# A change to a kernel

A Trainium2 kernel in raw Bass. Each change is traced through the code before it is run; then its result is given, and at the end why.

## The inputs

From the reference program:

~~~python
kernel_name = 'mk_gnn_preln_d4_gnn_r16_819a9d'
~~~

The reference program's inputs, by name, type and shape:

~~~text
x: float32 [6250, 96]
src: int32 [100000]
dst: int32 [100000]
edge_attr_32: float32 [100000, 32]
edge_type_8: int32 [100000]
L0_gnn_We: float32 [32, 96]
L0_gnn_be: float32 [96]
L0_gnn_W1: float32 [96, 96]
L0_gnn_b1: float32 [96]
L0_gnn_W2: float32 [96, 96]
L0_gnn_b2: float32 [96]
L0_gnn_gamma: float32 [96]
L0_gnn_beta: float32 [96]
L1_gnn_t_emb: float32 [1, 384]
L1_gnn_W1: float32 [96, 96]
L1_gnn_b1: float32 [96]
L1_gnn_W2: float32 [96, 96]
L1_gnn_b2: float32 [96]
L1_gnn_We: float32 [384, 96]
L1_gnn_be: float32 [96]
L2_gnn_weights: float32 [2, 8, 8, 12, 12]
L2_gnn_loop_w: float32 [2, 96, 96]
L2_gnn_bias: float32 [2, 96]
~~~

## The kernel

This version passes the check below. Parts that the changes do not touch are left out, as marked.

~~~python
import concourse.bass as bass
from concourse import mybir
from contextlib import ExitStack
F32, I32 = mybir.dt.float32, mybir.dt.int32
F16, F8, U8 = mybir.dt.float16, mybir.dt.float8e4, mybir.dt.uint8
ALU, ACT = mybir.AluOpType, mybir.ActivationFunctionType
X = mybir.AxisListType.X
P = 128
N, D, E = 6250, 96, 100000
NB = -(-N // P)
LAST = N - (NB - 1) * P
W = NB * D
ED = 32
RELS, BASES = 8, 8
SUB = D // BASES
T_DIM = 384
STEPS = 10
# ... lines 18 to 21 left out
ECP = EC + 1
CH = 71
NCH = EC // CH
assert NCH * CH == EC and NCH % 2 == 1
GT = 8
SLOTS = 4
# ... lines 28 to 33 stand in the diff
BANK = 512
CB = BANK // D
# ... lines 36 to 42 left out
SB = 7
SG = NB // SB
assert SG * SB == NB and SG == 7
GC = SB * P
PG = 2
HALF = GC // 2
PC = PG * GC
RING = 4
MOST = 16
ZS = 64.0
class Count:
    def __init__(self, sem):
        self.sem, self.value, self.kept = sem, 0, []
# ... lines 56 to 58 left out
    def enter(self, i, per):
        self.kept.append((self.value, per))
        self.value = self.value + i * per
        self.at = self.value
    def leave(self, trips):
        before, per = self.kept.pop()
        self.value = before + per * trips
def build(nc, x, src, dst, edge_attr_32, edge_type_8, L0_gnn_We, L0_gnn_be, L0_gnn_W1, L0_gnn_b1,
# ... lines 67 to 69 left out
    with ctx:
        ctx.enter_context(nc.allow_non_contiguous_dma("small weights, transposed on the way"))
        def sb(name, shape, dt=F32):
            return ctx.enter_context(nc.sbuf_tensor(name, shape, dt))
        def sem(name):
            return ctx.enter_context(nc.semaphore(name))
# ... lines 76 to 81 left out
        counts = nc.dram_tensor("edge_counts", (SG, P, NB * GC), U8).ap()
# ... lines 83 to 86 left out
        acc = sb("edge_sums", [P, W])
        tab = sb("own_term", [P, W])
        hT_whole = sb("h_transposed", [P, NB * P])
        hT = hT_whole[0:D, :]
        tile_rows = sb("table_rows_of_tiles", [P, 2 * T], I32)
        row_src, row_rel = tile_rows[:, 0:T], tile_rows[:, T:2 * T]
# ... lines 93 to 100 stand in the diff
        drow = sb("edge_target_row", [P, ECP], I32)
        sloc = sb("edge_source_place", [P, ECP])
        def work(k, dt=F32):
            whole, k = (tab, k) if k < 6 else (hT_whole, k)
            lo = k * ECP if k < 6 else 2 * CH * ED + (k - 6) * ECP
# ... lines 106 to 113 left out
        rows = sb("rows", [P, SLOTS, GT * D])
        flat = rows[:, :, :].rearrange("p s w -> p (s w)")
        low, high = flat[:, 0:ECP].bitcast(I32), flat[:, ECP:2 * ECP].bitcast(I32)
        onehot = sb("onehot", [P, 2, GT * P])
# ... lines 118 to 124 left out
        def bytes_of(a, lo, n, dt):
            size = 2 if dt == F16 else 1 if dt == F8 else 4
# ... lines 127 to 142 stand in the diff
        z = tab[:, :].bitcast(F16).rearrange("p (b f) -> p b f", f=2 * D)
# ... lines 144 to 146 left out
        ones = sb("ones", [P, P])
        before = sb("before", [P, P])
# ... lines 149 to 178 left out
        deg = {"dst": sb("deg_dst", [P, NB]), "src": sb("deg_src", [P, NB])}
# ... lines 180 to 188 left out
        hist_room = onehot[:, :, :].rearrange("p s w -> p (s w)").bitcast(mybir.dt.bfloat16)
        oh_loc = hist_room[:, 0:2 * HC * P].rearrange("p (s c n) -> p s c n", s=2, c=HC)
        oh_blk = hist_room[:, 2 * HC * P:2 * HC * (P + NB)].rearrange("p (s c b) -> p s c b", s=2, c=HC)
        blk_no = flat[:, 2 * ECP + T:2 * ECP + T + HC * NB]
        place_no = sb("place_no", [P, P], F16)
        zero_oh = sb("zero_oh", [P, P], F16)
        minus = sb("minus_16", [P, 1])
        most = sb("most", [P, 1])
        flag = sb("flag", [1, 1], I32)
        f1 = sb("L3_factor", [P, NB])
        f2 = sb("L3_last_factor", [P, NB])
# ... lines 200 to 205 stand in the diff
        weights_in = sem("weights_in")
# ... lines 207 to 226 left out
        hist_ready = sem("hist_ready")
# ... lines 228 to 241 stand in the diff
        counts_in = [sem(f"counts_in{i}") for i in range(SG)]
# ... lines 243 to 251 left out
        rec_arrived = [sem(f"rec_arrived{i}") for i in range(SLOTS)]
        rec_free = sem("rec_free")
# ... lines 254 to 260 stand in the diff
        eaw_ready = sem("eaw_ready")
        pre_ready = sem("pre_ready")
        msg_ready = sem("msg_ready")
        pool_begun = sem("pool_begun")
        sums_begun = sem("sums_begun")
        table_ready = sem("table_ready")
        table_out = sem("table_out")
        std_in = sem("std_in")
        std_out = sem("std_out")
# ... lines 270 to 297 left out
        def blocks(a, q=None, n=CB):
            v = a[:, :].rearrange("p (b f) -> p b f", f=D)
            return v if q is None else v[:, q * n:min(NB, (q + 1) * n), :]
        def by_node(s, lo=0, hi=NB):
# ... lines 302 to 311 stand in the diff
        @block.sync
        def _(sp):
# ... lines 314 to 317 left out
            sp.dma_start(blocks(xs)[:, 0:NB - 1, :], x[0:(NB - 1) * P, :].rearrange("(b p) f -> p b f", p=P)).then_inc(x_in, 16)
            sp.dma_start(blocks(xs)[0:LAST, NB - 1, :], x[(NB - 1) * P:N, :]).then_inc(x_in, 16)
# ... lines 320 to 325 left out
            for l in range(2):
                for b in range(BASES):
                    to = rw[l][b * SUB:(b + 1) * SUB, :].rearrange("i (r c) -> i r c", r=RELS)[:, :, b * SUB:(b + 1) * SUB]
# ... lines 329 to 354 left out
            for i in range(2):
                sp.wait_ge(scattered[i], 16 * CH * ((NCH + 1 - i) // 2))
            sp.wait_ge(last_scattered, 16)
            with sp.Fori(0, ROUNDS) as it:
                for g in range(SLOTS):
                    sp.wait_ge(rec_free, it * SLOTS + g + 1)
                    sp.dma_start(rec_in[:, g, :, :].rearrange("p t w -> p (t w)"),
                                 rec_dst_rows[:, bass.ds((it * SLOTS + g) * (GT * RW), GT * RW)]).then_inc(rec_arrived[g], 16)
# ... lines 363 to 369 stand in the diff
                sp.wait_ge(table_ready, 2 + k)
# ... lines 371 to 409 left out
        def _(pool):
            made = 0
# ... lines 412 to 433 left out
            at = bass.IndirectOffsetOnAxis
# ... lines 435 to 448 left out
            def gather(g, source, index, width=D):
                for j in range(GT):
                    pool.indirect_dma_start(out=rows[:, g, j * D:(j + 1) * D], out_offset=None, in_=source,
                                            in_offset=at(ap=index(g, j), axis=0)).then_inc(gathered[g], 16)
            pool.wait_ge(table_out, 16)
# ... lines 454 to 460 stand in the diff
                           allow_small_or_imprecise_dtypes=True).then_inc(col_no_made, 1)
            def gather_all(source, first):
                with pool.Fori(0, ROUNDS) as it:
                    for g in range(SLOTS):
                        pool.wait_ge(idx_in[g], (first - ROUNDS + it + 1) * 16)
# ... lines 466 to 495 left out
        def _(act):
# ... lines 497 to 528 left out
            with act.Fori(0, ROUNDS) as it:
                for g in range(SLOTS):
                    G = it * SLOTS + g
                    act.wait_ge(rec_arrived[g], 16 * (it + 1))
                    t0 = G * GT
# ... lines 534 to 566 left out
            nc.scalar.activation(t_sig[:, :], t_row[:, :], ACT.Sigmoid).then_inc(t_act, 1)
# ... lines 568 to 610 stand in the diff
            for l, site in enumerate(("L2a", "L2b")):
                keep_transposed(3 + l)
                for b in range(NB):
                    act.wait_ge(rel_ps[l], b + 1)
                    if b >= 2:
# ... lines 616 to 622 stand in the diff
            with act.If(over_most == 0):
                act.sem_inc(bank_free, SB)
                with act.Fori(0, STEPS) as k:
                    with act.Fori(0, SG) as g:
                        n = k * SG + g
                        act.wait_ge(sums_used, n + 1)
                        for j in range(SB):
                            act.wait_ge(bank_done, n * SB + SB + j + 1)
                            nc.scalar.copy(sums[:, j, :], banks[j][:, 0:2 * D]).then_inc(bank_free, 1)
            with act.Else():
                def put_src(slot, at_col, waits):
# ... lines 634 to 637 left out
                    nc.scalar.copy(stage_pos[:, slot, :], pos_src[:, bass.ds(at_col, CH)]).then_inc(s_staged, 1)
# ... lines 639 to 641 left out
                with act.Fori(0, (NCH - 3) // 2) as i:
                    for slot in range(2):
                        put_src(slot, (2 * i + 2 + slot) * CH, (i + 1) * (16 * CH))
                put_src(0, (NCH - 1) * CH, 16 * CH * ((NCH - 1) // 2))
# ... lines 646 to 654 stand in the diff
                nc.tensor.matmul(pbank[0][:, 0:NB], ones[:, :], cnt[:, :], start=True, stop=True)
                nc.tensor.matmul(pbank[1][:, 0:NB], before[:, :], cnt[:, :], start=True, stop=True)
                nc.tensor.matmul(tbank[0][0:NB, 0:1], cnt[:, :], ones[:, 0:1], start=True, stop=True).then_inc(tot_ready, 1)
# ... lines 658 to 660 left out
                for half in range(2):
                    last = nc.tensor.matmul(part[half][0:1, 0:T // 2], ones[0:NB, 0:1],
                                            tile_ge[:, half * (T // 2):(half + 1) * (T // 2)], start=True, stop=True)
                last.then_inc(off_ready, 1)
            for k in range(2):
                hist = pbank[k][:, 0:NB]
                def count(slot, number, columns, start=False, stop=False):
                    pe.wait_ge(hist_ready, number)
                    for c in range(columns):
                        last = nc.tensor.matmul(hist, oh_loc[:, slot, c, :], oh_blk[:, slot, c, :],
                                                start=start and c == 0, stop=stop)
                    last.then_inc(hist_used, 1)
                count(0, (HS + 1) * k + 1, HC, start=True)
                with pe.Fori(0, HS // 2) as i:
# ... lines 675 to 690 stand in the diff
                    pe.wait_ge(ea_packed, G + 1)
                    for half in range(2):
                        pe.wait_ge(eaT_sb, 2 * G + half + 1)
                        nc.tensor.transpose(tbank[0][:, 0:P], ea_flat[:, half * P:(half + 1) * P],
                                            ident[:, :]).then_inc(eaT_ps, 1)
                        pe.wait_ge(eaT_sb, 2 * G + half + 2)
                        pe.wait_ge(pre_ready, G + 1)
# ... lines 698 to 704 stand in the diff
                    if q >= 2:
                        pe.wait_ge(hT_sb[n], q - 1)
                    for b in range(4 * q, min(NB, 4 * q + 4)):
                        last = nc.tensor.transpose(tbank[q % 2][0:D, (b - 4 * q) * P:(b - 4 * q + 1) * P],
                                                   a[:, b * D:(b + 1) * D], ident[:, :])
                    last.then_inc(hT_ps[n], 1)
# ... lines 711 to 720 left out
            for q in range(NQ):
# ... lines 722 to 724 left out
                for b in range(CB * q, min(NB, CB * q + CB)):
                    last = nc.tensor.transpose(pbank[q % 2][:, (b - CB * q) * D:(b - CB * q + 1) * D],
# ... lines 727 to 729 left out
            for c in range(3):
                last = nc.tensor.matmul(pbank[0][:, 0:D], t_rep[:, c, :], we1[:, c, :], start=(c == 0), stop=(c == 2))
            last.then_inc(t_ps, 1)
            def project(n, w_, tn):
                for q in range(NQ):
# ... lines 735 to 737 left out
                    for b in range(CB * q, min(NB, CB * q + CB)):
# ... lines 739 to 779 stand in the diff
                pe.wait_ge(proj_used[2 + l], NQ)
                for b in range(NB):
# ... lines 782 to 785 left out
                    for half in range(2):
                        last = nc.tensor.matmul(pair[half][:, 0:4 * D], hT[:, b * P:(b + 1) * P],
                                                rw[l][:, half * 4 * D:(half + 1) * 4 * D], start=True, stop=True)
# ... lines 789 to 797 stand in the diff
                pe.sem_inc(slot_free, SG - 1)
                pe.sem_inc(bank_done, SB)
                with pe.Fori(0, STEPS) as k:
                    with pe.Fori(0, SG) as g:
                        n = k * SG + g
                        for c in range(SG):
                            pe.wait_ge(z_ready, k * SG + c + 1)
                            pe.wait_ge(counts_in[c], (n + 1) * 16)
                            for j in range(SB):
# ... lines 807 to 810 left out
                                for i in range(SB):
                                    last = nc.tensor.matmul(banks[j][:, 0:2 * D],
# ... lines 813 to 815 left out
                                if c == SG - 1:
                                    last.then_inc(bank_done, 1)
                            if c < SG - 1:
# ... lines 819 to 825 stand in the diff
            def then(ins):
                chain.step(ins)
                dve.wait_ge(chain.sem, chain.value)
            V = nc.vector
            V.memset(xs[:, (NB - 1) * D:W], 0.0)
            V.memset(we_diag[:, :], 0.0)
            V.memset(zero_oh[:, :], 0.0)
            V.memset(minus[:, :], -float(MOST))
            V.memset(over[:, :], 0.0)
            V.memset(rw[0][:, :], 0.0)
# ... lines 836 to 842 stand in the diff
                    V.bn_stats(stats[:, b, :], xs[:, b * D:(b + 1) * D]).then_inc(dve_step, 1)
                chain.value = chain.value + NB
                dve.wait_ge(dve_step, chain.value)
# ... lines 846 to 848 left out
                dve.wait_ge(dve_step, chain.value)
                V.tensor_scalar(rstd[:, :], mv[:, :, 1], 1e-5, None, ALU.add).then_inc(std_in, 1)
# ... lines 851 to 862 left out
            for key, loc, row in (("src", sloc, srow), ("dst", dloc, drow)):
                then(V.memset(blk[key][:, EC:ECP], 2.0 * NB))
                then(V.memset(loc[:, EC:ECP], 0.0))
                for lo, hi, n in ((0, EC, P), (EC, ECP, ER)):
# ... lines 867 to 871 left out
                    then(V.scalar_tensor_tensor(row[0:n, lo:hi], low[0:n, lo:hi], float(NB), high[0:n, lo:hi],
                                                ALU.mult, ALU.add))
            for lo, hi, n in ((0, EC, P), (EC, ECP, ER)):
# ... lines 875 to 881 stand in the diff
                dve.sem_inc(cnt_ready, 1)
                dve.wait_ge(tot_ready, k + 1)
                then(V.tensor_scalar(totT_i[:, :], tbank[0][0:NB, 0:1], float(P - 1), None, ALU.add))
                then(V.tensor_scalar(totT_i[:, :], totT_i[:, :], 7, None, ALU.logical_shift_right))
                then(V.tensor_scalar(totT[:, :], totT_i[:, :], 1.0, None, ALU.max))
                dve.sem_inc(tilesT_ready, 1)
                then(V.tensor_scalar(tot_i[:, :], pbank[0][:, 0:NB], float(P - 1), None, ALU.add))
                then(V.tensor_scalar(tot_i[:, :], tot_i[:, :], 7, None, ALU.logical_shift_right))
                then(V.tensor_scalar(tot[:, :], tot_i[:, :], 1.0, None, ALU.max))
                then(V.tensor_tensor_scan(ends[:, :], tot[:, :], acc[:, 0:NB], 0.0, ALU.add, ALU.add))
                then(V.tensor_tensor(start[:, :], ends[:, :], tot[:, :], ALU.subtract))
                then(V.scalar_tensor_tensor(start[:, :], start[:, :], float(P), pbank[1][:, 0:NB], ALU.mult, ALU.add))
                then(V.tensor_scalar(start[:, :], start[:, :], -1.0, None, ALU.add))
                dve.wait_ge(endT_ready, k + 1)
                then(V.tensor_copy(endT[:, :], tbank[1][0:NB, 0:1]))
# ... lines 897 to 905 stand in the diff
                    then(V.copy_predicated(pos_f, eq, cum))
                then(V.tensor_copy(low, pos_f))
                then(V.tensor_scalar(high, low, 7, None, ALU.logical_shift_right))
                then(V.tensor_scalar(low, low, P - 1, None, ALU.bitwise_and))
# ... lines 910 to 917 stand in the diff
                        dve.wait_ge(hist_used, used)
# ... lines 919 to 936 left out
            then(V.tensor_copy(deg["dst"][:, :], pbank[0][:, 0:NB]))
            then(V.tensor_copy(deg["src"][:, :], pbank[1][:, 0:NB]))
# ... lines 939 to 972 stand in the diff
                    n = t0 + j + f * T
                    dve.wait_ge(oh_free, n + 1)
                    V.tensor_scalar(cols_oh[j % RING][:, 0:width], col_no[:, 0:width], src_col[:, bass.ds(t0 + j, 1)], None,
# ... lines 976 to 992 stand in the diff
            V.tensor_tensor(h[:, :], h[:, :], acc[:, :], ALU.add).then_inc(hT_in[0], 1)
# ... lines 994 to 998 left out
            dve.wait_ge(dve_step, chain.value)
# ... lines 1000 to 1006 left out
            for q in range(NQ):
# ... lines 1008 to 1010 left out
                V.tensor_tensor(a, a, pbank[q % 2][:, 0:n * D].rearrange("p (b f) -> p b f", f=D), ALU.add).then_inc(back_used, 1)
            dve.wait_ge(back_used, NQ)
# ... lines 1013 to 1027 stand in the diff
            then(V.tensor_copy(w_col, norm2[:, :]))
            then(V.reciprocal(norm2[:, :], norm2[:, :]))
            dve.wait_ge(t_ps, 1)
            then(V.tensor_tensor(t_row[:, :], pbank[0][:, 0:D], be1_row[:, :], ALU.add))
            dve.sem_inc(t_pre, 1)
# ... lines 1033 to 1040 left out
            def projected(n, scale, row):
                for q in range(NQ):
# ... lines 1043 to 1045 left out
                    if scale is not None:
                        V.tensor_tensor(blocks(tab, q), p, by_node(scale, CB * q, CB * q + m), ALU.mult).then_inc(proj_used[n], 1)
                    else:
                        V.tensor_tensor(blocks(tab, q), p, by_feature(row, m), ALU.add).then_inc(proj_used[n], 1)
                dve.wait_ge(proj_used[n], NQ)
# ... lines 1051 to 1058 stand in the diff
                then(V.tensor_tensor(blocks(to), blocks(acc), by_feature(row[:, :], NB), ALU.add))
                dve.sem_inc(silu_in if n else hT_in[2], 1)
# ... lines 1061 to 1065 left out
            for l, site in enumerate(("L2a", "L2b")):
                dve.sem_inc(hT_in[3 + l], 1)
                projected(2 + l, None, bias2[:, l, :])
                for b in range(NB):
                    dve.wait_ge(rel_ps[l], b + 1)
                    if b >= 2:
# ... lines 1072 to 1079 stand in the diff
                    then(V.tensor_scalar(h[:, :], acc[:, :], 0.0, None, ALU.max))
# ... lines 1081 to 1091 stand in the diff
                chain = Count(dense_step)
# ... lines 1093 to 1129 left out
                dve.wait_ge(z_ready, (STEPS + 1) * SG)
                then(V.tensor_tensor(blocks(acc), blocks(acc), by_node(f2), ALU.mult))
                V.tensor_tensor(xs[:, :], xs[:, :], acc[:, :], ALU.add).then_inc(y_ready, 1)
            with dve.Else():
                chain = Count(general_step)
                then(V.tensor_tensor(blocks(tab), blocks(h), by_node(w_col), ALU.mult))
                then(V.tensor_scalar(h[:, :], h[:, :], ALPHA, None, ALU.mult))
                then(V.tensor_scalar(w_row, w_row, BETA, None, ALU.mult))
# ... lines 1138 to 1147 stand in the diff
                    dve.sem_inc(table_ready, 1)
                    chain.leave(STEPS)
                then(V.tensor_scalar(acc[:, :], acc[:, :], 1.0 / THETA, None, ALU.mult))
                V.tensor_tensor(xs[:, :], xs[:, :], acc[:, :], ALU.add).then_inc(y_ready, 1)
# ... lines 1152 to 1169 left out
~~~

## The check

Each version is built for the chip and then run in the instruction-level simulator with its race detector on. The run must end, and the outputs must be finite and agree with the reference within bounds. A version can fail by a data race, a semaphore race, a deadlock, NaN or inf, wrong values, a read of memory that it has not written, or a refusal by the build. The simulator fills memory that was never written with NaN and refuses most reads of bytes that still belong to an earlier tile. The race detector takes semaphore waits and drains, with what follows from them, as order. Queue order serves between TensorE's matmuls and transposes, except in the row-tile case below; on another engine it does not order a compute instruction's write after an earlier compute instruction's read, whatever the distance. It also counts as data races, when nothing orders them, two engines on one PSUM bank and 32-partition quadrant, reads included; two matmuls from different row tiles of one tiling mode into one bank and quadrant; and two Pool instructions in which different Q7 cores both read or both write the same 16 partitions, the cores being counted from each operand's start partition. A wait on an engine's compute instruction covers its earlier compute instructions. Most reads of SBUF or PSUM bytes last written under another tensor's name are refused, padding included.

## Change 1, to the kernel above

~~~diff
--- before.py
+++ after.py
@@ -28,6 +28,7 @@
 T = 832
 assert T >= E // P + NB and T % (GT * SLOTS) == 0
 ROUNDS = T // (GT * SLOTS)
+PADT = GT
 GROUPS = T // GT
 RW = 36
 SW = 2
@@ -93,8 +94,8 @@
         src_col = sb("source_column", [P, T])
         by_src = tile_rows[:, :].rearrange("p (t w) -> p t w", w=SW)
         loc_dst = sb("place_of_target", [P, T])
-        off_dst = sb("block_offset_dst", [1, T], I32)
-        off_src = sb("block_offset_src", [1, T], I32)
+        tiles_dst = sb("block_of_tile_dst", [1, T + 2 * PADT], I32)
+        tiles_src = sb("block_of_tile_src", [1, T + 2 * PADT], I32)
         pos_dst = sb("record_row_dst", [P, ECP], I32)
         pos_src = sb("record_row_src", [P, ECP], I32)
         srow, rrow, dloc = tile_rows[:, 0:ECP], tile_rows[:, ECP:2 * ECP], loc_dst[:, 0:ECP]
@@ -127,16 +128,15 @@
             return a[:, lo // 4:(lo + n * size) // 4].bitcast(dt) if dt != F32 else a[:, lo // 4:lo // 4 + n]
         cols_oh = [bytes_of(hT_whole, i * PC * 2, PC, F16) for i in range(RING)]
         rows_oh = [bytes_of(hT_whole, RING * PC * 2 + i * P * 2, P, F16) for i in range(RING)]
-        over_out = bytes_of(hT_whole, RING * (PC + P) * 2, PC, F16)
-        counted = bytes_of(hT_whole, RING * (PC + P) * 2 + PC * 2, PC, F8)
-        assert RING * (PC + P) * 2 + PC * 3 <= NB * P * 4
+        whole_counts = bytes_of(hT_whole, RING * (PC + P) * 2, PC, F16)
+        over_out = bytes_of(hT_whole, RING * (PC + P) * 2 + PC * 2, PC, F16)
+        counted = bytes_of(hT_whole, RING * (PC + P) * 2 + PC * 4, PC, F8)
+        assert RING * (PC + P) * 2 + PC * 5 <= NB * P * 4
         stage_f = stage[:, :, :, :].rearrange("p s c w -> p (s c w)").bitcast(F32)
         rel_bytes = 2 * RELS * D * 4
         col_no = bytes_of(stage_f, rel_bytes, PC, F16)
-        flags = stage_f[0:1, (rel_bytes + PC * 2) // 4:(rel_bytes + PC * 2) // 4 + 3 * T].bitcast(I32)
-        is_first, is_last, blk_of = flags[:, 0:T], flags[:, T:2 * T], flags[:, 2 * T:3 * T]
-        assert rel_bytes + PC * 2 + 3 * T * 4 <= 2 * CH * RW * 4
-        over = sb("over_16", [P, NB * 16])
+        assert rel_bytes + PC * 2 <= 2 * CH * RW * 4
+        over = sb("over_16", [P, NB * 4])
         slot_bytes = SB * GC
         slots = [bytes_of(hT_whole, i * slot_bytes, slot_bytes, F8) for i in range(4)] \
             + [bytes_of(stage_f, i * slot_bytes, slot_bytes, F8) for i in range(3)]
@@ -200,6 +200,7 @@
         banks = [ctx.enter_context(nc.psum_tensor(f"bank{i}", [P, BANK], F32)) for i in range(8)]
         wide = banks[0:4]
         tbank, pbank, part = banks[0:2], banks[2:4], banks[4:8]
+        summed = banks[7][:, 0:D]
         consts = sem("consts")
         edges_in = sem("edges_in")
         x_in = sem("x_in")
@@ -228,14 +229,15 @@
         hist_used = sem("hist_used")
         hist_out = sem("hist_out")
         idx_in = [sem(f"idx_in{i}") for i in range(SLOTS)]
-        flags_ready = sem("flags_ready")
         col_no_made = sem("col_no_made")
+        kept = sem("kept")
+        packed = sem("packed")
+        checked = sem("checked")
+        tiles_known = sem("tiles_known")
         oh_ready = sem("count_onehot_ready")
         oh_free = sem("count_onehot_free")
         act_begun = sem("act_begun")
-        counted_ready = sem("counted_ready")
         counts_out = [sem(f"counts_out{i}") for i in range(4)]
-        evac_done = sem("evac_done")
         most_ready = sem("most_ready")
         most_ps = sem("most_ps")
         flag_ready = sem("flag_ready")
@@ -254,7 +256,6 @@
         gathered = [sem(f"gathered{i}") for i in range(SLOTS)]
         onehot_ready = sem("onehot_ready")
         rows_free = sem("rows_free")
-        part_free = sem("part_free")
         ea_packed = sem("ea_packed")
         eaT_ps = sem("eaT_ps")
         eaT_sb = sem("eaT_sb")
@@ -302,10 +303,12 @@
             return s[:, lo:hi].unsqueeze(2).broadcast_to([P, hi - lo, D])
         def by_feature(r, n):
             return r.unsqueeze(1).broadcast_to([P, n, D])
-        def load_row(eng, a, at, most):
-            return nc.values_load_multi_w_load_instructions(
-                a[0:1, bass.ds(at, GT)], engines=(eng.engine,), min_val=0, max_val=most,
-                skip_runtime_bounds_check_because="they are flags, or clamped to the last block's when made")[1]
+        def blocks_of(eng, tiles, t0):
+            def load(at, n, most):
+                return nc.values_load_multi_w_load_instructions(
+                    tiles[0:1, bass.ds(t0 + at, n)], engines=(eng.engine,), min_val=0, max_val=most,
+                    skip_runtime_bounds_check_because="the blocks are clamped to the last one when they are made")[1]
+            return load(PADT - 1, 1, NB) + load(PADT, GT, NB - 1), load(PADT + GT, 1, NB)
         FIRST = {"L0": 0, "L1a": ROUNDS, "L1b": 2 * ROUNDS, "L2a": 3 * ROUNDS, "L2b": 4 * ROUNDS}
         L3_FIRST = 5 * ROUNDS
         block = ctx.enter_context(nc.Block())
@@ -363,7 +366,7 @@
             def stage_rows(first, source):
                 with sp.Fori(0, ROUNDS) as it:
                     for g in range(SLOTS):
-                        sp.wait_ge(rows_free, (first + it) * SLOTS + g + 1)
+                        sp.wait_ge(rows_free, ((first + it) * SLOTS + g + 1) * GT)
                         sp.dma_start(idx_st[:, g, :], source(it * (SLOTS * GT) + g * GT)).then_inc(idx_in[g], 16)
             sp.wait_ge(msg_ready, GROUPS)
             for k, site in enumerate(("L1a", "L1b")):
@@ -454,7 +457,7 @@
             with pool.Fori(0, ROUNDS) as it:
                 for g in range(SLOTS):
                     pool.wait_ge(rec_arrived[g], 16 * (it + 1))
-                    pool.wait_ge(rows_free, it * SLOTS + g + 1)
+                    pool.wait_ge(rows_free, (it * SLOTS + g + 1) * GT)
                     begin()
                     gather(g, table, lambda g, j: rec_in[:, g, j, 0:1])
             nc.gpsimd.iota(col_no, pattern=[[1, PC]], base=0, channel_multiplier=0,
@@ -568,43 +571,63 @@
             act.wait_ge(root_in, 1)
             nc.scalar.sqrt(factors[:, :, :], factors[:, :, :]).then_inc(root_out, 1)
             std(2)
-            act.sem_inc(evac_done, 1)
             for f in range(4):
                 act.sem_inc(counts_out[f], 16)
-            def keep_counts(f):
+            act.sem_inc(checked, 1)
+            def keep_sums(first, tiles):
+                with act.Fori(0, ROUNDS) as it:
+                    for g in range(SLOTS):
+                        of, after = blocks_of(act, tiles, it * (SLOTS * GT) + g * GT)
+                        of = of + after
+                        for j in range(GT):
+                            n = (first + it) * (SLOTS * GT) + g * GT + j
+                            with act.If(of[j + 1] != of[j + 2]):
+                                act.wait_ge(rows_free, n + SLOTS * GT + 1)
+                                act.sem_inc(act_begun, 1)
+                                nc.scalar.copy(acc[:, bass.ds(of[j + 1] * D, D)], summed).then_inc(kept, 1)
+                            with act.Else():
+                                act.sem_inc(kept, 1)
+            def keep_counts(first, f):
                 groups = min(PG, SG - f * PG)
                 with act.Fori(0, ROUNDS) as it:
                     for g in range(SLOTS):
                         t0 = it * (SLOTS * GT) + g * GT
-                        last = load_row(act, is_last, t0, 1)
-                        of = load_row(act, blk_of, t0, NB - 1)
+                        of, after = blocks_of(act, tiles_dst, t0)
+                        of = of + after
                         for j in range(GT):
-                            t, n = t0 + j, t0 + j + f * T
-                            with act.If(last[j] != 0):
+                            t, n, b = t0 + j, t0 + j + f * T, of[j + 1]
+                            with act.If(b != of[j + 2]):
                                 act.wait_ge(oh_free, n + RING + 1)
+                                act.wait_ge(checked, n + 1)
+                                act.sem_inc(act_begun, 1)
+                                nc.scalar.copy(acc[:, bass.ds(b * D, D)], summed)
+                                for i in range(2 * groups):
+                                    last = nc.scalar.copy(whole_counts[:, i * HALF:(i + 1) * HALF], wide[i][:, 0:HALF])
+                                last.then_inc(kept, 1)
+                                act.wait_ge(kept, (first + it) * (SLOTS * GT) + g * GT + j + 2)
                                 act.wait_ge(counts_out[f], (t + 1) * 16)
                                 act.sem_inc(act_begun, 1)
-                                for i in range(2 * groups):
-                                    nc.scalar.copy(counted[:, i * HALF:(i + 1) * HALF], wide[i][:, 0:HALF], saturate=False)
-                                    last_in = nc.scalar.activation(
-                                        over_out[:, i * HALF:(i + 1) * HALF], wide[i][:, 0:HALF], ACT.Relu,
-                                        bias=minus[:, 0:1], accum_out=over[:, bass.ds(of[j] * 16 + 4 * f + i, 1)])
-                                last_in.then_inc(counted_ready, 1)
-                                act.wait_ge(counted_ready, n + 1)
-                                to = counts[f * PG:f * PG + groups, :, bass.ds(of[j] * GC, GC)]
+                                nc.scalar.copy(counted[:, 0:groups * GC], whole_counts[:, 0:groups * GC],
+                                               saturate=False).then_inc(packed, 1)
+                                act.wait_ge(packed, n + 1)
+                                to = counts[f * PG:f * PG + groups, :, bass.ds(b * GC, GC)]
                                 act.dma_start(to.rearrange("g p c -> p g c"),
                                               counted[:, 0:groups * GC].bitcast(U8).rearrange("p (g c) -> p g c", g=groups)
                                               ).then_inc(counts_out[f], 16)
+                                nc.scalar.activation(over_out[:, 0:groups * GC], whole_counts[:, 0:groups * GC],
+                                                     ACT.Relu, bias=minus[:, 0:1],
+                                                     accum_out=over[:, bass.ds(b * 4 + f, 1)]).then_inc(checked, 1)
                             with act.Else():
-                                act.sem_inc(counted_ready, 1)
+                                act.sem_inc(kept, 1)
+                                act.sem_inc(packed, 1)
                                 act.sem_inc(counts_out[f], 16)
-                            act.sem_inc(evac_done, 1)
+                                act.sem_inc(checked, 1)
                 act.wait_ge(counts_out[f], 16 * (T + 1))
-            act.wait_ge(flags_ready, 1)
+                act.wait_ge(checked, (f + 1) * T + 1)
             keep_transposed(1)
-            keep_counts(0)
+            keep_counts(FIRST["L1a"], 0)
             keep_transposed(2)
-            keep_counts(1)
+            keep_counts(FIRST["L1b"], 1)
             act.wait_ge(silu_in, 1)
             nc.scalar.activation(acc[:, :], tab[:, :], ACT.Sigmoid).then_inc(silu_out, 1)
             std(3)
@@ -616,7 +639,7 @@
                         act.wait_ge(rel_out[l][b % 2], 16 * (b // 2))
                     lo = (tbank if b % 2 else pbank)[0]
                     nc.scalar.copy(rel_st[:, b % 2, 0:4 * D], lo[:, 0:4 * D]).then_inc(rel_a[l], 1)
-                keep_counts(2 + l)
+                keep_counts(FIRST[site], 2 + l)
             std(4)
             act.wait_ge(flag_ready, 1)
             over_most = act.value_load(flag[0:1, 0:1], min_val=0, max_val=1)
@@ -646,9 +669,11 @@
                 act.wait_ge(s_scattered[1], 16 * CH * ((NCH - 1) // 2))
                 nc.scalar.copy(stage[0:ER, 1, 0, 0:1], drow[0:ER, EC:ECP])
                 nc.scalar.copy(stage[0:ER, 1, 0, 1:2].bitcast(F32), sloc[0:ER, EC:ECP]).then_inc(last_staged, 1)
+                with act.Fori(0, STEPS) as k:
+                    keep_sums(L3_FIRST + k * ROUNDS, tiles_src)
         @block.tensor
         def _(pe):
-            pe.sem_inc(rows_free, SLOTS)
+            pe.sem_inc(rows_free, SLOTS * GT)
             pe.wait_ge(consts, CONSTS)
             for k in range(2):
                 pe.wait_ge(cnt_ready, k + 1)
@@ -675,16 +700,30 @@
                     for s in range(2):
                         count(1 - s, (HS + 1) * k + 2 + 2 * i + s, HC)
                 count(1, (HS + 1) * (k + 1), 1, stop=True)
-            def scatter_add(g, G):
+            def sum_tiles(g, G, tiles, t0, f=None):
+                of, _ = blocks_of(pe, tiles, t0)
+                halves = 0 if f is None else 2 * min(PG, SG - f * PG)
                 pe.wait_ge(onehot_ready, G + 1)
-                pe.wait_ge(part_free, G + 1)
+                def products(j, first):
+                    nc.tensor.matmul(summed, onehot[:, g % 2, j * P:(j + 1) * P], rows[:, g, j * D:(j + 1) * D],
+                                     start=first, stop=True, skip_group_check=True).then_inc(rows_free, 1)
+                    for i in range(halves):
+                        last = nc.tensor.matmul(wide[i][:, 0:HALF], rows_oh[j % RING],
+                                                cols_oh[j % RING][:, i * HALF:(i + 1) * HALF], start=first,
+                                                stop=True, skip_group_check=True)
+                    if halves:
+                        last.then_inc(oh_free, 1)
                 for j in range(GT):
-                    to = part[2 * (g % 2) + j // 4][:, (j % 4) * D:(j % 4 + 1) * D]
-                    last = nc.tensor.matmul(to, onehot[:, g % 2, j * P:(j + 1) * P],
-                                            rows[:, g, j * D:(j + 1) * D], start=True, stop=True)
-                last.then_inc(rows_free, 1)
+                    if halves:
+                        pe.wait_ge(oh_ready, t0 + j + f * T + 1)
+                    with pe.If(of[j + 1] != of[j]):
+                        pe.wait_ge(kept, G * GT + j + 1)
+                        products(j, True)
+                    with pe.Else():
+                        products(j, False)
             pe.wait_ge(weights_in, 16 * WEIGHTS)
             pe.wait_ge(hist_out, 1)
+            pe.wait_ge(tiles_known, 1)
             with pe.Fori(0, ROUNDS) as it:
                 for g in range(SLOTS):
                     G = it * SLOTS + g
@@ -698,7 +737,7 @@
                         last = nc.tensor.matmul(pbank[half][:, 0:4 * D], eaT[:, :], we_diag[:, :], start=True, stop=True)
                     last.then_inc(eaw_ready, 1)
                     pe.wait_ge(msg_ready, G + 1)
-                    scatter_add(g, G)
+                    sum_tiles(g, G, tiles_dst, G * GT)
             def transpose_nodes(n, a):
                 pe.wait_ge(hT_in[n], 1)
                 for q in range(NT):
@@ -739,41 +778,21 @@
                         last = nc.tensor.matmul(pbank[q % 2][:, (b - CB * q) * D:(b - CB * q + 1) * D],
                                                 hT[:, b * P:(b + 1) * P], w_[:, :], start=True, stop=True)
                     last.then_inc(proj_ps[n], 1)
-            def count_tiles(f, t0):
-                first = load_row(pe, is_first, t0, 1)
-                halves = 2 * min(PG, SG - f * PG)
-                for j in range(GT):
-                    n = t0 + j + f * T
-                    with pe.If(first[j] != 0):
-                        pe.wait_ge(evac_done, n + 1)
-                        for i in range(halves):
-                            nc.tensor.matmul(wide[i][:, 0:HALF], zero_oh[:, :], col_no[:, 0:HALF], start=True,
-                                             stop=True, skip_group_check=True)
-                    pe.wait_ge(oh_ready, n + 1)
-                    for i in range(halves):
-                        last = nc.tensor.matmul(wide[i][:, 0:HALF], rows_oh[j % RING],
-                                                cols_oh[j % RING][:, i * HALF:(i + 1) * HALF], start=False,
-                                                stop=True, skip_group_check=True)
-                    last.then_inc(oh_free, 1)
-            def sum_edges(first, f=None):
+            def sum_edges(first, tiles, f=None):
                 with pe.Fori(0, ROUNDS) as it:
                     for g in range(SLOTS):
                         pe.wait_ge(gathered[g], (first + it + 1) * (16 * GT))
-                        scatter_add(g, (first + it) * SLOTS + g)
-                        if f is not None:
-                            count_tiles(f, it * (SLOTS * GT) + g * GT)
-                if f is not None:
-                    pe.wait_ge(evac_done, (f + 1) * T + 1)
+                        sum_tiles(g, (first + it) * SLOTS + g, tiles, it * (SLOTS * GT) + g * GT, f)
+                pe.wait_ge(kept, (first + ROUNDS) * (SLOTS * GT) + 1)
             transpose_nodes(1, h)
             pe.wait_ge(t_pre, 1)
             project(0, w1b, 1)
-            pe.wait_ge(flags_ready, 1)
             pe.wait_ge(proj_used[0], NQ)
-            sum_edges(FIRST["L1a"], 0)
+            sum_edges(FIRST["L1a"], tiles_dst, 0)
             transpose_nodes(2, acc)
             project(1, w2b, 2)
             pe.wait_ge(proj_used[1], NQ)
-            sum_edges(FIRST["L1b"], 1)
+            sum_edges(FIRST["L1b"], tiles_dst, 1)
             for l, site in enumerate(("L2a", "L2b")):
                 transpose_nodes(3 + l, h)
                 project(2 + l, lw[l], 3 + l)
@@ -789,9 +808,9 @@
                     last.then_inc(rel_ps[l], 1)
                 pe.wait_ge(rel_a[l], NB)
                 pe.wait_ge(rel_b[l], NB)
-                sum_edges(FIRST[site], 2 + l)
+                sum_edges(FIRST[site], tiles_dst, 2 + l)
             pe.wait_ge(most_ready, 1)
-            nc.tensor.matmul(banks[7][0:1, 0:1], most[:, :], ones[:, 0:1], start=True, stop=True).then_inc(most_ps, 1)
+            nc.tensor.matmul(banks[6][0:1, 0:1], most[:, :], ones[:, 0:1], start=True, stop=True).then_inc(most_ps, 1)
             pe.wait_ge(flag_ready, 1)
             over_most = pe.value_load(flag[0:1, 0:1], min_val=0, max_val=1)
             with pe.If(over_most == 0):
@@ -819,7 +838,7 @@
                                 last.then_inc(slot_free, 1)
             with pe.Else():
                 with pe.Fori(0, STEPS) as k:
-                    sum_edges(L3_FIRST + k * ROUNDS)
+                    sum_edges(L3_FIRST + k * ROUNDS, tiles_src)
         @block.vector
         def _(dve):
             chain = Count(dve_step)
@@ -836,7 +855,7 @@
             V.memset(rw[1][:, :], 0.0)
             V.memset(stage[:, :, :, :].bitcast(F32).rearrange("p s c w -> p (s c w)"), 0.0)
             V.memset(acc[:, :], 0.0).then_inc(memset_done, 1)
-            dve.sem_inc(part_free, 2)
+            dve.sem_inc(kept, 1)
             dve.sem_inc(pre_ready, 1)
             def norm(number, relu_to):
                 for b in range(NB):
@@ -875,7 +894,7 @@
                 then(V.scalar_tensor_tensor(rrow[0:n, lo:hi], srow[0:n, lo:hi], float(RELS),
                                             ints["type"][0:n, lo:hi], ALU.mult, ALU.add))
             dve.wait_ge(consts, CONSTS)
-            def sort(k, key, pos, off):
+            def sort(k, key, pos, tiles):
                 for b in range(NB):
                     then(V.tensor_scalar(cum, blk[key], float(b), 0.0, ALU.is_equal, ALU.add,
                                          accum_out=cnt[:, b:b + 1]))
@@ -897,9 +916,11 @@
                 then(V.tensor_scalar(tile_ge[:, :], tile_no[:, :], endT[:, 0:1], None, ALU.is_ge))
                 dve.sem_inc(ge_ready, 1)
                 dve.wait_ge(off_ready, k + 1)
+                then(V.memset(tiles[:, :].bitcast(F32), 0.0))
+                then(V.tensor_scalar(tiles[:, :], tiles[:, :], float(NB), None, ALU.add))
                 for half in range(2):
-                    then(V.tensor_scalar(off[0:1, half * (T // 2):(half + 1) * (T // 2)], part[half][0:1, 0:T // 2],
-                                         float(NB - 1), float(D), ALU.min, ALU.mult))
+                    lo = PADT + half * (T // 2)
+                    then(V.tensor_scalar(tiles[0:1, lo:lo + T // 2], part[half][0:1, 0:T // 2], float(NB - 1), None, ALU.min))
                 for b in range(NB):
                     then(V.tensor_scalar(eq, blk[key], float(b), None, ALU.is_equal))
                     then(V.tensor_tensor_scan(cum, eq, zero_row, start[:, b:b + 1], ALU.add, ALU.add))
@@ -910,8 +931,9 @@
                 V.scalar_tensor_tensor(pos[:, :], low, float(T), high, ALU.mult, ALU.add).then_inc(pos_ready, 1)
                 dve.wait_ge(pos_ready, k + 1)
             then(V.memset(pos_f, 0.0))
-            sort(0, "dst", pos_dst, off_dst)
-            sort(1, "src", pos_src, off_src)
+            sort(0, "dst", pos_dst, tiles_dst)
+            sort(1, "src", pos_src, tiles_src)
+            dve.sem_inc(tiles_known, 1)
             def hist(k, key, loc):
                 def make(slot, c0, n, used):
                     if used is not None:
@@ -939,34 +961,33 @@
             dve.sem_inc(hist_out, 1)
             V.tensor_tensor(blocks(tab), blocks(h), by_feature(be_row[:, :], NB), ALU.add).then_inc(table_ready, 1)
             def make_onehot(g, G, places_of):
-                dve.wait_ge(rows_free, G + SLOTS - 1)
+                dve.wait_ge(rows_free, (G + SLOTS - 1) * GT)
                 V.tensor_tensor(onehot[:, g % 2, :].rearrange("p (t n) -> p t n", t=GT),
                                 places[:, :].rearrange("p (t n) -> p t n", t=GT),
                                 places_of.unsqueeze(2).broadcast_to([P, GT, P]), ALU.is_equal).then_inc(onehot_ready, 1)
-            def add_products(g, G, t0, off):
-                to = load_row(dve, off, t0, (NB - 1) * D)
-                dve.wait_ge(rows_free, G + SLOTS + 1)
-                for j in range(GT):
-                    a = acc[:, bass.ds(to[j], D)]
-                    p = part[2 * (g % 2) + j // 4][:, (j % 4) * D:(j % 4 + 1) * D]
-                    then(V.tensor_tensor(a, a, p, ALU.add))
-                dve.sem_inc(part_free, 1)
             with dve.Fori(0, ROUNDS) as it:
-                chain.enter(it, SLOTS * GT)
                 for g in range(SLOTS):
                     G = it * SLOTS + g
                     dve.wait_ge(rec_arrived[g], 16 * (it + 1))
                     make_onehot(g, G, rec_in[:, g, :, 2].bitcast(F32))
+                    of, after = blocks_of(dve, tiles_dst, G * GT)
+                    of = of + after
                     dve.wait_ge(gathered[g], (it + 1) * (16 * GT))
                     dve.wait_ge(eaw_ready, G + 1)
                     for half in range(2):
                         a = rows[:, g, half * 4 * D:(half + 1) * 4 * D]
                         last = V.tensor_tensor(a, a, pbank[half][:, 0:4 * D], ALU.add)
                     last.then_inc(pre_ready, 1)
-                    add_products(g, G, it * (SLOTS * GT) + g * GT, off_dst)
+                    for j in range(GT):
+                        n = G * GT + j
+                        with dve.If(of[j + 1] != of[j + 2]):
+                            dve.wait_ge(rows_free, n + SLOTS * GT + 1)
+                            V.tensor_copy(acc[:, bass.ds(of[j + 1] * D, D)], summed).then_inc(kept, 1)
+                        with dve.Else():
+                            dve.sem_inc(kept, 1)
                     dve.wait_ge(msg_ready, G + 1)
                     dve.sem_inc(rec_free, 1)
-                chain.leave(ROUNDS)
+            dve.wait_ge(kept, T + 1)
             def count_onehots(f, t0):
                 width = min(PG, SG - f * PG) * GC
                 for j in range(GT):
@@ -976,17 +997,14 @@
                                     ALU.is_equal)
                     V.tensor_scalar(rows_oh[j % RING], place_no[:, :], loc_dst[:, bass.ds(t0 + j, 1)], None,
                                     ALU.is_equal).then_inc(oh_ready, 1)
-            def sum_edges(first, off, places_of, f=None):
+            def sum_edges(first, places_of, f=None):
                 with dve.Fori(0, ROUNDS) as it:
-                    chain.enter(it, SLOTS * GT)
                     for g in range(SLOTS):
-                        G = (first + it) * SLOTS + g
                         t0 = it * (SLOTS * GT) + g * GT
-                        make_onehot(g, G, places_of(t0))
+                        make_onehot(g, (first + it) * SLOTS + g, places_of(t0))
                         if f is not None:
                             count_onehots(f, t0)
-                        add_products(g, G, t0, off)
-                    chain.leave(ROUNDS)
+                dve.wait_ge(kept, (first + ROUNDS) * (SLOTS * GT) + 1)
                 if f is not None:
                     dve.wait_ge(oh_free, (f + 1) * T + RING)
                     then(V.tensor_scalar(src_col[:, :], src_col[:, :], -float(PC), None, ALU.add))
@@ -1013,15 +1031,8 @@
             then(V.tensor_scalar(src_col[:, :], src_col[:, :], -1.0, -float(P * NB - 1), ALU.add, ALU.mult))
             then(V.scalar_tensor_tensor(src_col[:, :], row_src, float(P), src_col[:, :], ALU.mult, ALU.add))
             then(V.tensor_copy(place_no[:, :], places[:, 0:P]))
-            then(V.memset(flags.bitcast(F32), 0.0))
-            then(V.tensor_tensor(is_first[:, 1:T], off_dst[:, 1:T], off_dst[:, 0:T - 1], ALU.not_equal))
-            then(V.tensor_tensor(is_last[:, 0:T - 1], off_dst[:, 1:T], off_dst[:, 0:T - 1], ALU.not_equal))
-            then(V.tensor_scalar(is_first[:, 0:1], is_first[:, 0:1], 1.0, None, ALU.add))
-            then(V.tensor_scalar(is_last[:, T - 1:T], is_last[:, T - 1:T], 1.0, None, ALU.add))
-            then(V.tensor_scalar(blk_of, off_dst[:, :], 1.0 / D, None, ALU.mult))
             dve.wait_ge(col_no_made, 1)
             dve.sem_inc(oh_free, RING)
-            dve.sem_inc(flags_ready, 1)
             then(V.tensor_scalar(dinv, deg["dst"][:, :], 1.0, None, ALU.add))
             then(V.tensor_scalar(norm2[:, :], deg["dst"][:, :], 1.0, None, ALU.max))
             then(V.tensor_scalar(w_row, deg["src"][:, :], 1.0, None, ALU.max))
@@ -1051,8 +1062,7 @@
             for n, row in ((0, b1_row), (1, b2_row)):
                 projected(n, dinv, None)
                 dve.sem_inc(table_ready, 1)
-                then(V.memset(acc[:, :], 0.0))
-                sum_edges(FIRST["L1a" if n == 0 else "L1b"], off_dst, lambda t: loc_dst[:, bass.ds(t, GT)], n)
+                sum_edges(FIRST["L1a" if n == 0 else "L1b"], lambda t: loc_dst[:, bass.ds(t, GT)], n)
                 to = tab if n else acc
                 then(V.tensor_tensor(acc[:, :], acc[:, :], tab[:, :], ALU.add))
                 then(V.tensor_tensor(blocks(acc), blocks(acc), by_node(dinv), ALU.mult))
@@ -1072,8 +1082,7 @@
                         dve.wait_ge(rel_out[l][b % 2], 16 * (b // 2))
                     hi = (tbank if b % 2 else pbank)[1]
                     V.tensor_copy(rel_st[:, b % 2, 4 * D:8 * D], hi[:, 0:4 * D]).then_inc(rel_b[l], 1)
-                then(V.memset(acc[:, :], 0.0))
-                sum_edges(FIRST[site], off_dst, lambda t: loc_dst[:, bass.ds(t, GT)], 2 + l)
+                sum_edges(FIRST[site], lambda t: loc_dst[:, bass.ds(t, GT)], 2 + l)
                 then(V.tensor_tensor(blocks(acc), blocks(acc), by_node(norm2), ALU.mult))
                 then(V.tensor_tensor(acc[:, :], acc[:, :], tab[:, :], ALU.add))
                 if l == 0:
@@ -1081,11 +1090,12 @@
                 else:
                     then(V.tensor_tensor(xs[:, :], xs[:, :], acc[:, :], ALU.add))
             norm(4, h)
-            dve.wait_ge(evac_done, 4 * T + 1)
+            dve.wait_ge(checked, 4 * T + 1)
             then(V.tensor_reduce(most[:, :], over[:, :], X, ALU.max))
+            then(V.tensor_scalar(most[:, :], most[:, :], 1.0, None, ALU.min))
             dve.sem_inc(most_ready, 1)
             dve.wait_ge(most_ps, 1)
-            then(V.tensor_scalar(flag[:, :], banks[7][0:1, 0:1], 0.0, None, ALU.is_gt))
+            then(V.tensor_scalar(flag[:, :], banks[6][0:1, 0:1], 0.0, None, ALU.is_gt))
             dve.sem_inc(flag_ready, 1)
             over_most = dve.value_load(flag[0:1, 0:1], min_val=0, max_val=1)
             with dve.If(over_most == 0):
@@ -1138,10 +1148,8 @@
                 dve.sem_inc(table_ready, 1)
                 dve.wait_ge(by_src_in, 16)
                 with dve.Fori(0, STEPS) as k:
-                    chain.enter(k, T + 4)
-                    then(V.memset(acc[:, :], 0.0))
-                    dve.sem_inc(sums_begun, 1)
-                    sum_edges(L3_FIRST + k * ROUNDS, off_src, lambda t: by_src[:, bass.ds(t, GT), 1].bitcast(F32))
+                    chain.enter(k, 3)
+                    sum_edges(L3_FIRST + k * ROUNDS, lambda t: by_src[:, bass.ds(t, GT), 1].bitcast(F32))
                     then(V.tensor_tensor(blocks(acc), blocks(acc), by_node(w_row), ALU.mult))
                     then(V.tensor_tensor(acc[:, :], acc[:, :], h[:, :], ALU.add))
                     then(V.tensor_tensor(blocks(tab), blocks(acc), by_node(w_col), ALU.mult))
~~~

### Trace

1. Hunks in order.
- `PADT = GT` is added. `off_*` becomes `tiles_dst`/`tiles_src`, `[1, T + 16]` I32.
- `whole_counts` (F16) joins `hT_whole`, the flags leave `stage_f`, and `over` shrinks to `NB * 4`.
- `summed = banks[7][:, 0:D]`. Semaphores `kept`, `packed`, `checked` and `tiles_known` are new; `flags_ready`, `counted_ready`, `evac_done` and `part_free` go.
- `load_row` becomes `blocks_of`. `rows_free` counts tiles instead of groups, in SP, Pool, PE and DVE.
- ACT gets `keep_sums` and a rewritten `keep_counts`.
- PE gets `sum_tiles`, accumulating in bank 7 across tiles; the zeroing matmuls go.
- DVE's sort writes padded block numbers. Its first loop copies `summed` to `acc`; later loops leave that to ACT. The memsets of `acc` ahead of the later loops go.
- The flag matmul moves to bank 6, and `most` is clamped to 1.

2. Space. `over` loses NB*12*4 = 49*48 = 2352 bytes per partition, and the two tile rows gain 2*16*4 = 128, so SBUF shrinks. In `hT_whole`, PC = 2*896 = 1792: 4*(1792+128)*2 + 1792*5 = 15360 + 8960 = 24320, and NB*P*4 = 25088. The assert holds. `whole_counts` starts at 15360, `over_out` at 18944, `counted` at 22528; all divide by 4.

3. Are the padded rows right? `then(V.memset(tiles[:, :].bitcast(F32), 0.0))` followed by adding NB fills all 848 ints with 49; entries 8..839 then get the clamped blocks. For t0=0, `of` is entry 7 (49) and entries 8..15, and `after` is entry 16. Tile 0 compares 0 != 49 and starts a group. For t0=824, `after` is entry 840 = 49, so tile 831 ends one. The bounds NB, NB-1, NB fit those loads. Each block has at least one tile through `ALU.max` with 1, so all 49 column groups of `acc` are written. Dropping the memsets leaves no unwritten hole.

4. Who orders the reads of `tiles_dst`? PE waits on `tiles_known`, raised after `then` steps. ACT reads them after the L0 work, behind `root_in` and the transposes that DVE signals later than the sort. DVE wrote them itself with waits. Closed.

5. `rows_free` values. PE starts it at 32, one more per product. DVE for tile n waits for n+33, that is, product n complete. Pool for G=0 waits for 8 and for G=4 waits for 40, where group 0 is done. `make_onehot` at G=2 waits for 40: group 0 done, its slot free. Consistent.

6. PSUM accumulation. The first product has `start=first` True, so bank 7's bits are cleared over all quadrants and the data overwritten. Later ones accumulate. The wide banks 0..3 are separate from bank 7, and each group has its own bank. TensorE writes keep issue order. `part` includes bank 7, but the sort uses only `part[0]` and `part[1]`, banks 4 and 5, before `hist_out`. The flag in bank 6 is apart from all of these. Values come out right if each evacuation is complete before the next start.

7. Is it complete? Start of block at tile m: `pe.wait_ge(kept, G * GT + j + 1)`, value m+1. DVE begins with `dve.sem_inc(kept, 1)`, then one increment per tile. With block 0 ending at tile 16, say, tile 16 issues `V.tensor_copy(acc[...], summed).then_inc(kept, 1)`. Before it, `kept` is 1+16 = 17. PE at tile 17 waits for 18, meant to be the copy's increment.

8. What does DVE do after issuing that copy? Tile 17 is normally not the last of its block (100000 edges over 49 blocks gives about 16 tiles on average), so it takes `with dve.Else(): dve.sem_inc(kept, 1)`. No wait on the copy stands between. The Trainium skill's PSUM page says that a sequencer-only increment fires once prior instructions are dispatched, not when they complete. So 18 can be reached by tile 17's increment with the copy still reading bank 7. PE then runs `start=True` into bank 7 against the DVE read.

9. Can DVE be held before tile 17's branch? If 17 opens a new group, DVE first makes the onehot and waits for `eaw_ready` and other semaphores; those are not the copy's own completion, though its `pre_ready` increment from a later DVE instruction would cover the copy, and PE reaches the product only through `msg_ready`. That case closes. Inside a group, j=0..6 ending a block, nothing intervenes: the branch uses registers already loaded. With 48 block boundaries on arbitrary tile numbers, most fall inside a group.

10. A one-tile block after the boundary takes the If arm and waits for `rows_free`, which needs PE's product, which needs the copy; that is sound. Ordinary blocks are not.

11. The same pattern in `keep_sums`: `nc.scalar.copy(...).then_inc(kept, 1)`, then the next tile's `act.sem_inc(kept, 1)`. In `keep_counts`, however, `act.wait_ge(kept, ... + 2)` follows the copies before any further increment, so that one is sound. `packed` is also awaited. `checked` and `counts_out` may have later increments overtake, yet their waits ask for the sum of all increments issued so far, so no other increment can stand in.

12. Deadlock? PE at tile m needs increments of tiles below m; DVE or ACT at tile n needs product n only. ACT's `oh_free` wait n+5 equals RING plus n+1 products. DVE's count onehots run at most RING ahead on `oh_free`. No cycle. Final totals: `kept` T+1 after L0, and `FIRST["L1a"]` = ROUNDS continues the numbering.

13. Operands. ACT and DVE read FP32 PSUM and write SBUF; `counted` is written from SBUF F16 to F8; nothing touches PSUM from Pool. The count F16 copy is exact for small integers, and `over` is read after `checked` reaches 4T+1, with all 4*49 columns written.

14. Weighing. Values, space and liveness hold. The fault is in L0's evacuation: the wait on `kept` can be met either by the copy's increment or by the following tile's bare `sem_inc`. That is met first as a semaphore race; the PSUM bank 7 read against the PE write is its consequence and could be named instead. Only a reading in which the bare increment covers the earlier copy would save it. The forecast is a semaphore race.

Verdict before the run: it fails with a semaphore race (chance of passing: 30 in 100).

### Result

The version failed with a semaphore race.

~~~text
SemaphoreRace: DVE (I-19970) increments semaphore 135:kept from 115 to 116 and is not ordered after PE (I-12648)'s wait for it >= 115, which can be met by DVE (I-19947) (incremented it to 115) and also by this update: on hardware the wait may pass after either.
~~~

## Trying a fix

Step 8 found it: PE's `wait_ge(kept, 115)` opens tile 114, tile 113's DVE copy makes 115, and tile 114's increment makes 116 unordered. A wait on `kept` after the copy supplies the order; `keep_sums`, step 11's second place, needs it too.

~~~diff
--- before.py
+++ after.py
@@ -586,4 +586,5 @@
                                 act.sem_inc(act_begun, 1)
                                 nc.scalar.copy(acc[:, bass.ds(of[j + 1] * D, D)], summed).then_inc(kept, 1)
+                                act.wait_ge(kept, n + 2)
                             with act.Else():
                                 act.sem_inc(kept, 1)
@@ -984,4 +985,5 @@
                             dve.wait_ge(rows_free, n + SLOTS * GT + 1)
                             V.tensor_copy(acc[:, bass.ds(of[j + 1] * D, D)], summed).then_inc(kept, 1)
+                            dve.wait_ge(kept, n + 2)
                         with dve.Else():
                             dve.sem_inc(kept, 1)
~~~

Tile n's copy raises `kept` to n + 2, so each added wait needs only increments already issued and cannot deadlock. Every later increment then follows those that PE's wait counted, and `keep_counts` already has this form. Space and totals stay the same. The remaining risk is a later fault the early race hid: the removed `sums_begun` increment may have a waiter in left-out lines, or the general branch may race. A pass is likely. Chance of passing: 77 in 100.

The patched version passed the check.

The pass confirms the wait after DVE's copy in L0. It does not test the two added waits apart, nor show that `keep_sums` ran; the patched version was not run on a chip. The patch cures the fault and keeps the whole change, giving up only what either engine could issue during such a copy. The forecast's `sums_begun` waiter was a guess at left-out lines, and the pass leaves it open if the general branch did not run. Of the printed increments of `kept`, no others need mending: `keep_counts` already waits.

## Why change 1 failed

For a wait for at least a count, an increment that it did not count, but which could meet it, must come after the wait, or after the increments that it did count; here it came after neither. The mechanism is on the Trainium skill's PSUM page: a semaphore op waits only for dispatch of earlier engine instructions.

Before the change, `then` awaited each DVE add ahead of `dve.sem_inc(part_free, 1)`.

A chip could be harmed: PE could write bank 7 while DVE reads it, which that page lists as a collision with wrong data.

The trace in hindsight. The trace's forecast of a semaphore race was right, and steps 7 and 8 decided it. Step 11 named a second place, `keep_sums`; the patched version adds `act.wait_ge(kept, n + 2)` there. The result settles the doubt in step 14 whether a bare increment covers the earlier copy: the message does not accept it. Step 4 leaned on `root_in`, whose increment is in left-out lines, and step 9 on `msg_ready`, likewise raised there; neither carries the finding. Step 6 sets bank 6 apart from `part`, which is `banks[4:8]` and so includes it; the printed sort uses only `part[0]` and `part[1]`, banks 4 and 5, and the finding does not turn on it.

To carry over. When a change makes one semaphore count both completion increments of engine instructions and bare `sem_inc`, check that each increment which a wait did not count, but which could meet it, is ordered after that wait or after the increments that the wait counted.
